# Initial credits on the residual-statistics and final-output semaphores, with their wait values shifted

A Trainium2 kernel in raw Bass, reviewed for correctness before it was run.

## The reference

~~~python
import numpy as np
import jax
import jax.numpy as jnp
def _softmax(x, axis=-1):
    return jax.nn.softmax(x, axis=axis)
def _gelu(x):
    return jax.nn.gelu(x, approximate=True)
def _silu(x):
    return jax.nn.silu(x)
def _sigmoid(x):
    return jax.nn.sigmoid(x)
def _layernorm(x, axis=-1, eps=1e-05):
    m = jnp.mean(x, axis=axis, keepdims=True)
    v = jnp.var(x, axis=axis, keepdims=True)
    return (x - m) / jnp.sqrt(v + eps)
def _scatter_add(tgt, idx, src, axis=0):
    return tgt.at[idx].add(src)
def _segment_sum(src, seg, n):
    return jax.ops.segment_sum(src, seg, n)
kernel_name = 'mk_sandwich_d2_jaxref_r8_deec10'
def setup_inputs(seed: int=0):
    np.random.seed(seed)
    _w = jnp.asarray
    def _L0_attn_setup():
        import jax, jax.numpy as jnp
        import numpy as np
        D_MODEL, D_STATE, HEAD_DIM, EXPAND, K, N_GROUPS = (128, 128, 64, 2, 4, 1)
        D_INNER = EXPAND * D_MODEL
        N_HEADS = D_INNER // HEAD_DIM
        D_PROJ = 2 * D_INNER + 2 * N_GROUPS * D_STATE + N_HEADS
        EPS = 1e-06
        def _silu(v):
            return v * jax.nn.sigmoid(v)
        key = jax.random.key(seed)
        ks = jax.random.split(key, 8)
        B, L = (2, 256)
        x = jax.random.normal(ks[0], (B, L, D_MODEL), dtype=jnp.float32)
        norm_w = jnp.ones((D_MODEL,), jnp.float32)
        in_proj_w = jax.random.normal(ks[1], (D_PROJ, D_MODEL), jnp.float32) * D_MODEL ** (-0.5)
        conv_w = jax.random.normal(ks[2], (D_INNER, 1, K), jnp.float32) * K ** (-0.5)
        conv_b = jnp.zeros((D_INNER,), jnp.float32)
        A_log = jnp.log(jax.random.uniform(ks[3], (N_HEADS,)) * 15.0 + 1.0)
        D = jnp.ones((N_HEADS,), jnp.float32)
        dt_bias = jnp.log(jax.random.uniform(ks[4], (N_HEADS,)) * 0.099 + 0.001)
        out_proj_w = jax.random.normal(ks[5], (D_MODEL, D_INNER), jnp.float32) * D_INNER ** (-0.5)
        return {'x': x, 'norm_w': norm_w, 'in_proj_w': in_proj_w, 'conv_w': conv_w, 'conv_b': conv_b, 'A_log': A_log, 'D': D, 'dt_bias': dt_bias, 'out_proj_w': out_proj_w}
    _L0_attn_in = _L0_attn_setup()
    def _L0_ffn_setup():
        import jax, jax.numpy as jnp
        import numpy as np
        TOP_K = 2
        EPS = 1e-09
        key = jax.random.key(seed)
        ks = jax.random.split(key, 6)
        B, T, D, H, E = (4, 256, 128, 256, 8)
        x = jax.random.normal(ks[0], (B, T, D), dtype=jnp.float32)
        Wg = jax.random.normal(ks[1], (E, D), dtype=jnp.float32) * 0.02
        W1 = jax.random.normal(ks[2], (E, 2 * H, D), dtype=jnp.float32) * 0.02
        b1 = jax.random.normal(ks[3], (E, 2 * H), dtype=jnp.float32) * 0.02
        Wo = jax.random.normal(ks[4], (D, H), dtype=jnp.float32) * 0.02
        bo = jax.random.normal(ks[5], (D,), dtype=jnp.float32) * 0.02
        return {'x': x, 'Wg': Wg, 'W1': W1, 'b1': b1, 'Wo': Wo, 'bo': bo}
    _L0_ffn_in = _L0_ffn_setup()
    def _L1_attn_setup():
        import jax, jax.numpy as jnp
        import numpy as np
        DIM = 128
        G = 32
        QK = 128
        HID = 256
        NUM_BUCKETS = 32
        MAX_DIST = 128
        BIAS_SCALE = QK ** 0.5
        LN_EPS = 1e-05
        def t5_rel_bias(rel_table):
            pos = jnp.arange(G)
            rel = pos[None, :] - pos[:, None]
            n = jnp.maximum(-rel, 0)
            max_exact = NUM_BUCKETS // 2
            is_small = n < max_exact
            ln_ratio = np.log(MAX_DIST / max_exact)
            val_large = max_exact + (jnp.log(jnp.maximum(n, 1).astype(jnp.float32) / max_exact) / ln_ratio * (NUM_BUCKETS - max_exact)).astype(jnp.int32)
            val_large = jnp.minimum(val_large, NUM_BUCKETS - 1)
            bucket = jnp.where(is_small, n, val_large)
            return rel_table[bucket] * BIAS_SCALE
        key = jax.random.key(seed)
        ks = jax.random.split(key, 10)
        s = 0.02
        return {'x': jax.random.normal(ks[0], (4, 512, DIM), dtype=jnp.float32), 'ln_w': jnp.ones((DIM,), jnp.float32), 'ln_b': jnp.zeros((DIM,), jnp.float32), 'Wh': jax.random.normal(ks[1], (DIM, 2 * HID), jnp.float32) * s, 'bh': jnp.zeros((2 * HID,), jnp.float32), 'Wqk': jax.random.normal(ks[2], (DIM, QK), jnp.float32) * s, 'bqk': jnp.zeros((QK,), jnp.float32), 'qk_w': jax.random.normal(ks[3], (4, QK), jnp.float32) * s + 1.0, 'qk_b': jnp.zeros((4, QK), jnp.float32), 'rel_table': jax.random.normal(ks[4], (NUM_BUCKETS,), jnp.float32) * s, 'Wout': jax.random.normal(ks[5], (HID, DIM), jnp.float32) * s, 'bout': jnp.zeros((DIM,), jnp.float32)}
    _L1_attn_in = _L1_attn_setup()
    def _L1_ffn_setup():
        import jax, jax.numpy as jnp
        import numpy as np
        DIM = 128
        HIDDEN = 384
        SCALE = 1.0 / 127.0
        def _dequant(w_int, dtype):
            return w_int.astype(dtype) * jnp.asarray(SCALE, dtype)
        key = jax.random.key(seed)
        k_x, k_g, k_u, k_d = jax.random.split(key, 4)
        x = jax.random.normal(k_x, (4, 256, DIM), dtype=jnp.float32)
        w_gate = jax.random.randint(k_g, (HIDDEN, DIM), -127, 128, dtype=jnp.int32)
        w_up = jax.random.randint(k_u, (HIDDEN, DIM), -127, 128, dtype=jnp.int32)
        w_down = jax.random.randint(k_d, (DIM, HIDDEN), -127, 128, dtype=jnp.int32)
        return {'x': x, 'w_gate': w_gate, 'w_up': w_up, 'w_down': w_down}
    _L1_ffn_in = _L1_ffn_setup()
    _d = {'L0_attn_x': _L0_attn_in['x'], 'L0_attn_norm_w': _L0_attn_in['norm_w'], 'L0_attn_in_proj_w': _L0_attn_in['in_proj_w'], 'L0_attn_conv_w': _L0_attn_in['conv_w'], 'L0_attn_conv_b': _L0_attn_in['conv_b'], 'L0_attn_A_log': _L0_attn_in['A_log'], 'L0_attn_D': _L0_attn_in['D'], 'L0_attn_dt_bias': _L0_attn_in['dt_bias'], 'L0_attn_out_proj_w': _L0_attn_in['out_proj_w'], 'L0_ffn_Wg': _L0_ffn_in['Wg'], 'L0_ffn_W1': _L0_ffn_in['W1'], 'L0_ffn_b1': _L0_ffn_in['b1'], 'L0_ffn_Wo': _L0_ffn_in['Wo'], 'L0_ffn_bo': _L0_ffn_in['bo'], 'L1_attn_ln_w': _L1_attn_in['ln_w'], 'L1_attn_ln_b': _L1_attn_in['ln_b'], 'L1_attn_Wh': _L1_attn_in['Wh'], 'L1_attn_bh': _L1_attn_in['bh'], 'L1_attn_Wqk': _L1_attn_in['Wqk'], 'L1_attn_bqk': _L1_attn_in['bqk'], 'L1_attn_qk_w': _L1_attn_in['qk_w'], 'L1_attn_qk_b': _L1_attn_in['qk_b'], 'L1_attn_rel_table': _L1_attn_in['rel_table'], 'L1_attn_Wout': _L1_attn_in['Wout'], 'L1_attn_bout': _L1_attn_in['bout'], 'L1_ffn_w_gate': _L1_ffn_in['w_gate'], 'L1_ffn_w_up': _L1_ffn_in['w_up'], 'L1_ffn_w_down': _L1_ffn_in['w_down']}
    _x0 = _d['L0_attn_x']
    _d['L0_attn_x'] = jax.random.normal(jax.random.fold_in(jax.random.key(seed), 1), (8, 512, 128), dtype=_x0.dtype)
    del _x0
    return _d
def reference(L0_attn_x, L0_attn_norm_w, L0_attn_in_proj_w, L0_attn_conv_w, L0_attn_conv_b, L0_attn_A_log, L0_attn_D, L0_attn_dt_bias, L0_attn_out_proj_w, L0_ffn_Wg, L0_ffn_W1, L0_ffn_b1, L0_ffn_Wo, L0_ffn_bo, L1_attn_ln_w, L1_attn_ln_b, L1_attn_Wh, L1_attn_bh, L1_attn_Wqk, L1_attn_bqk, L1_attn_qk_w, L1_attn_qk_b, L1_attn_rel_table, L1_attn_Wout, L1_attn_bout, L1_ffn_w_gate, L1_ffn_w_up, L1_ffn_w_down):
    def _L0_attn_ref(x, norm_w, in_proj_w, conv_w, conv_b, A_log, D, dt_bias, out_proj_w):
        import jax, jax.numpy as jnp
        import numpy as np
        D_MODEL, D_STATE, HEAD_DIM, EXPAND, K, N_GROUPS = (128, 128, 64, 2, 4, 1)
        D_INNER = EXPAND * D_MODEL
        N_HEADS = D_INNER // HEAD_DIM
        D_PROJ = 2 * D_INNER + 2 * N_GROUPS * D_STATE + N_HEADS
        EPS = 1e-06
        def _silu(v):
            return v * jax.nn.sigmoid(v)
        Bsz, L, _ = x.shape
        residual = x
        xn = x * jax.lax.rsqrt(jnp.mean(x * x, axis=-1, keepdims=True) + EPS) * norm_w
        proj = xn @ in_proj_w.T
        i = 0
        z = proj[..., i:i + D_INNER]
        i += D_INNER
        x_ssm = proj[..., i:i + D_INNER]
        i += D_INNER
        bc = N_GROUPS * D_STATE
        Bm = proj[..., i:i + bc].reshape(Bsz, L, N_GROUPS, D_STATE)
        i += bc
        Cm = proj[..., i:i + bc].reshape(Bsz, L, N_GROUPS, D_STATE)
        i += bc
        dt_raw = proj[..., i:i + N_HEADS]
        xc = jnp.transpose(x_ssm, (0, 2, 1))
        xc = jax.lax.conv_general_dilated(xc, conv_w, window_strides=(1,), padding=[(K - 1, 0)], dimension_numbers=('NCH', 'OIH', 'NCH'), feature_group_count=D_INNER)
        xc = xc + conv_b[None, :, None]
        x_conv = _silu(jnp.transpose(xc, (0, 2, 1)))
        dt = jax.nn.softplus(dt_raw + dt_bias)
        dA = jnp.exp(-jnp.exp(A_log)[None, None, :] * dt)
        x_heads = x_conv.reshape(Bsz, L, N_HEADS, HEAD_DIM)
        dt_x = dt[..., None] * x_heads
        group_idx = jnp.arange(N_HEADS) // (N_HEADS // N_GROUPS)
        Bg = Bm[:, :, group_idx, :]
        Cg = Cm[:, :, group_idx, :]
        def step(h, inp):
            dA_t, dtx_t, B_t, C_t = inp
            h = h * dA_t[..., None, None] + dtx_t[..., None] * B_t[:, :, None, :]
            y_t = jnp.einsum('bhpn,bhn->bhp', h, C_t)
            return (h, y_t)
        h0 = jnp.zeros((Bsz, N_HEADS, HEAD_DIM, D_STATE), jnp.float32)
        xs = (jnp.moveaxis(dA, 1, 0).astype(jnp.float32), jnp.moveaxis(dt_x, 1, 0).astype(jnp.float32), jnp.moveaxis(Bg, 1, 0).astype(jnp.float32), jnp.moveaxis(Cg, 1, 0).astype(jnp.float32))
        _, y = jax.lax.scan(step, h0, xs)
        y = jnp.moveaxis(y, 0, 1).astype(x.dtype)
        y = y + D[None, None, :, None] * x_heads
        y = y.reshape(Bsz, L, D_INNER) * _silu(z)
        return residual + y @ out_proj_w.T
    def _L0_ffn_ref(x, Wg, W1, b1, Wo, bo):
        import jax, jax.numpy as jnp
        import numpy as np
        TOP_K = 2
        EPS = 1e-09
        E = Wg.shape[0]
        gate_logits = jnp.einsum('btd,ed->bte', x, Wg)
        gate_scores = jax.nn.softmax(gate_logits, axis=-1)
        topk_val, topk_idx = jax.lax.top_k(gate_scores, TOP_K)
        topk_val = topk_val / (topk_val.sum(axis=-1, keepdims=True) + EPS)
        comb = (jax.nn.one_hot(topk_idx, E, dtype=x.dtype) * topk_val[..., None]).sum(axis=-2)
        out = jnp.zeros_like(x)
        for e in range(E):
            h = jnp.einsum('btd,hd->bth', x, W1[e]) + b1[e]
            a, b = jnp.split(h, 2, axis=-1)
            g = a * jax.nn.sigmoid(b)
            eo = jnp.einsum('bth,dh->btd', g, Wo) + bo
            out = out + eo * comb[..., e:e + 1]
        return out
    def _L1_attn_ref(x, ln_w, ln_b, Wh, bh, Wqk, bqk, qk_w, qk_b, rel_table, Wout, bout):
        import jax, jax.numpy as jnp
        import numpy as np
        DIM = 128
        G = 32
        QK = 128
        HID = 256
        NUM_BUCKETS = 32
        MAX_DIST = 128
        BIAS_SCALE = QK ** 0.5
        LN_EPS = 1e-05
        def t5_rel_bias(rel_table):
            pos = jnp.arange(G)
            rel = pos[None, :] - pos[:, None]
            n = jnp.maximum(-rel, 0)
            max_exact = NUM_BUCKETS // 2
            is_small = n < max_exact
            ln_ratio = np.log(MAX_DIST / max_exact)
            val_large = max_exact + (jnp.log(jnp.maximum(n, 1).astype(jnp.float32) / max_exact) / ln_ratio * (NUM_BUCKETS - max_exact)).astype(jnp.int32)
            val_large = jnp.minimum(val_large, NUM_BUCKETS - 1)
            bucket = jnp.where(is_small, n, val_large)
            return rel_table[bucket] * BIAS_SCALE
        b, n, _ = x.shape
        g = G
        ng = n // g
        mu = jnp.mean(x, -1, keepdims=True)
        var = jnp.var(x, -1, keepdims=True)
        normed = (x - mu) * jax.lax.rsqrt(var + LN_EPS) * ln_w + ln_b
        hv = jax.nn.silu(normed @ Wh + bh)
        v, gate = jnp.split(hv, 2, axis=-1)
        qk = jax.nn.silu(normed @ Wqk + bqk)
        qk4 = qk[..., None, :] * qk_w + qk_b
        quad_q, lin_q, quad_k, lin_k = [qk4[..., h, :] for h in range(4)]
        grp = lambda t: t.reshape(b, ng, g, t.shape[-1])
        quad_q, quad_k, lin_q, lin_k, vg = map(grp, (quad_q, quad_k, lin_q, lin_k, v))
        sim = jnp.einsum('bgid,bgjd->bgij', quad_q, quad_k) / g
        sim = sim + t5_rel_bias(rel_table)
        attn = jnp.square(jax.nn.relu(sim))
        causal_mask = jnp.triu(jnp.ones((g, g), bool), 1)
        attn = jnp.where(causal_mask, 0.0, attn)
        quad_out = jnp.einsum('bgij,bgje->bgie', attn, vg)
        lin_kv = jnp.einsum('bgnd,bgne->bgde', lin_k, vg) / g
        lin_kv = jnp.cumsum(lin_kv, axis=1)
        lin_kv = jnp.pad(lin_kv, ((0, 0), (1, 0), (0, 0), (0, 0)))[:, :-1]
        lin_out = jnp.einsum('bgde,bgnd->bgne', lin_kv, lin_q)
        out = gate * (quad_out + lin_out).reshape(b, n, HID)
        return out @ Wout + bout + x
    def _L1_ffn_ref(x, w_gate, w_up, w_down):
        import jax, jax.numpy as jnp
        import numpy as np
        DIM = 128
        HIDDEN = 384
        SCALE = 1.0 / 127.0
        def _dequant(w_int, dtype):
            return w_int.astype(dtype) * jnp.asarray(SCALE, dtype)
        wg = _dequant(w_gate, x.dtype)
        wu = _dequant(w_up, x.dtype)
        wd = _dequant(w_down, x.dtype)
        gate = jnp.einsum('bsd,hd->bsh', x, wg)
        up = jnp.einsum('bsd,hd->bsh', x, wu)
        h = jax.nn.silu(gate) * up
        return jnp.einsum('bsh,dh->bsd', h, wd)
    x = L0_attn_x
    x = x + _layernorm(_L0_attn_ref(_layernorm(x, axis=-1), L0_attn_norm_w, L0_attn_in_proj_w, L0_attn_conv_w, L0_attn_conv_b, L0_attn_A_log, L0_attn_D, L0_attn_dt_bias, L0_attn_out_proj_w), axis=-1)
    x = x + _layernorm(_L0_ffn_ref(_layernorm(x, axis=-1), L0_ffn_Wg, L0_ffn_W1, L0_ffn_b1, L0_ffn_Wo, L0_ffn_bo), axis=-1)
    x = x + _layernorm(_L1_attn_ref(_layernorm(x, axis=-1), L1_attn_ln_w, L1_attn_ln_b, L1_attn_Wh, L1_attn_bh, L1_attn_Wqk, L1_attn_bqk, L1_attn_qk_w, L1_attn_qk_b, L1_attn_rel_table, L1_attn_Wout, L1_attn_bout), axis=-1)
    x = x + _layernorm(_L1_ffn_ref(_layernorm(x, axis=-1), L1_ffn_w_gate, L1_ffn_w_up, L1_ffn_w_down), axis=-1)
    return x
_drawn_inputs = setup_inputs
def setup_inputs(seed=0):
    import zlib
    import numpy as np
    out = dict(_drawn_inputs(seed))
    spreads = {'L0_attn_norm_w': (1.0, 0.2),
     'L0_attn_conv_b': (0.0, 0.1),
     'L0_attn_D': (1.0, 0.2),
     'L1_attn_ln_w': (1.0, 0.6),
     'L1_attn_ln_b': (0.0, 0.8),
     'L1_attn_bh': (0.0, 0.8),
     'L1_attn_bqk': (0.0, 2.0),
     'L1_attn_qk_b': (0.0, 2.0),
     'L1_attn_bout': (0.0, 0.8)}
    factors = {'L1_attn_Wh': 8.0,
     'L1_attn_Wqk': 8.0,
     'L1_attn_qk_w': 64.0,
     'L1_attn_rel_table': 64.0,
     'L1_attn_Wout': 8.0}
    for name, (base, spread) in spreads.items():
        noise = np.random.default_rng([zlib.crc32(name.encode()), seed]).standard_normal(out[name].shape)
        drawn = base * np.exp(spread * noise) if base else spread * noise
        out[name] = jnp.asarray(drawn.astype(out[name].dtype))
    for name, factor in factors.items():
        out[name] = (out[name] * factor).astype(out[name].dtype)
    return out
~~~

## The kernel before

This version passed the check below.

Parts that the change does not touch are left out, as marked.

~~~python
import concourse.bass as bass
from concourse import mybir
from contextlib import ExitStack
ALU = mybir.AluOpType
ACT = mybir.ActivationFunctionType
AX = mybir.AxisListType
F32 = mybir.dt.float32
F32R = mybir.dt.float32r
BF16 = mybir.dt.bfloat16
I32 = mybir.dt.int32
U32 = mybir.dt.uint32
P = 128
SEQS, TOK = 8, 512
CH = TOK // P
NT = SEQS * CH
HEADS, HD = 4, 64
INNER = HEADS * HD
EXPERTS, HID = 8, 256
GROUP = 32
FFN = 384
LN_EPS, RMS_EPS, TOP_EPS = 1e-5, 1e-6, 1e-9
FAR = -1e30
GATE_AT = (0, 1, 6, 12, 13, 15, 16, 17, 18, 20, 23, 24)
GATE_STEPS = 26
# ... lines 25 to 27 left out
BUCKETS = t5_buckets()
def build(nc, x_in, vectors, rows, in_wT, W1T, b1, squares, W4, b4, Wff, out):
    ctx = ExitStack()
    with ctx:
        def sb(name, shape, dt=F32):
            return ctx.enter_context(nc.sbuf_tensor(name, shape, dt))
        def sem(name):
            return ctx.enter_context(nc.semaphore(name))
        X = sb("X", [P, SEQS, CH, P])
        RES = sb("RES", [P, SEQS, CH, P])
        res_shift = sb("res_shift", [P, SEQS, CH])
        res_rstd = sb("res_rstd", [P, SEQS, CH])
        ps = ctx.enter_context(nc.psum_tensor("ps", [P, 8, 512], F32))
# ... lines 41 to 58 left out
        w1 = RES[:].rearrange("p s c d -> p s (c d)")
        w1_hi = sb("w1_hi", [P, EXPERTS, 512], F32R)
        w1_lo = sb("w1_lo", [P, EXPERTS, 512], F32R)
        wg_parts = sb("wg_parts", [P, 2, EXPERTS], F32R)
        wg_hi, wg_lo = wg_parts[:, 0], wg_parts[:, 1]
        columns = sb("columns", [P, 23])
        normw, convb, dskip, lnw, lnb = (columns[:, a:b] for a, b in ((0, 1), (9, 11), (11, 13), (13, 14), (14, 15)))
        convw = columns[:, 1:9].rearrange("p (h k) -> p h k", h=2)
        qkw, qkb = columns[:, 15:19], columns[:, 19:23]
        shared = sb("shared", [P, 296])
        alog, dtb, table = shared[:, 0:4], shared[:, 4:8], shared[0:GROUP, 8:40]
        bo_rows, bout_rows = shared[:, 40:168], shared[:, 168:296]
        out_weights = sb("out_weights", [P, 6, P])
        w_out, w_o, w_att = (out_weights[:, 2 * k:2 * k + 2] for k in range(3))
        w4 = sb("w4", [P, 648])
        wg = w4[:, 640:648]
        w4s = sb("w4s", [P, 640])
        w4_hi = sb("w4_hi", [P, 640], F32R)
        w4_lo = sb("w4_lo", [P, 640], F32R)
        b4r = sb("b4r", [1, 640])
        lnb_avg = sb("lnb_avg", [P, P])
        shifted = sb("shifted", [GROUP, 65])
        wffn = sb("wffn", [P, 3 * FFN])
        wffn_i = wffn[:].bitcast(I32)
        wff, wdn = wffn[:, 0:2 * FFN], wffn[:, 2 * FFN:].rearrange("p (m n) -> p m n", m=3)
        wff_hi = sb("wff_hi", [P, 2 * FFN], F32R)
        wff_lo = sb("wff_lo", [P, 2 * FFN], F32R)
        ZT_hi = [sb(f"ZT_hi{k}", [P, TOK], F32R) for k in range(2)]
        ZT_lo = [sb(f"ZT_lo{k}", [P, TOK], F32R) for k in range(2)]
        Z = sb("Z", [P, CH, P])
        add = sb("add", [P, CH, P])
        stats_t = sb("stats_t", [P, CH, 6])
        mv = sb("mv", [P, CH, 2])
        vars_t = sb("vars_t", [P, 2, CH])
        rstds = sb("rstds", [P, 2, CH])
        negmean = sb("negmean", [P, CH])
        prod = sb("prod", [P, CH])
        shift = sb("shift", [P, CH])
        credit = sb("credit", [1, 2])
        z1 = sb("z1", [P, CH, P])
        rstats_t = sb("rstats_t", [P, CH, 6])
        rmv = sb("rmv", [P, CH, 2])
        rvar = sb("rvar", [P, CH])
        rnegmean = sb("rnegmean", [P, CH])
        scratch = nc.dram_tensor("rel_scratch", [GROUP * 65], F32, kind="Internal").ap()
        parts_scratch = nc.dram_tensor("parts_scratch", [P * 3 * P], BF16, kind="Internal").ap()
        early = ExitStack()
        def sb(name, shape, dt=F32):
            return early.enter_context(nc.sbuf_tensor(name, shape, dt))
        x_shift = sb("x_shift", [P, SEQS, CH])
        x_rstd = sb("x_rstd", [P, SEQS, CH])
        XT_hi = sb("XT_hi", [P, SEQS, TOK], F32R)
        XT_lo = sb("XT_lo", [P, SEQS, TOK], F32R)
        NC = NT * HEADS
        cpartsT = sb("cpartsT", [P, 3, P], BF16)
        dt_t, ecum_t, etail_t, dec_t = (sb(n, [P, SEQS, CH, HEADS]) for n in ("dt_t", "ecum_t", "etail_t", "dec_t"))
        expA = sb("expA", [P, HEADS])
        parts = sb("parts", [P, NT, P], BF16)
        headrows = sb("headrows", [P, HEADS, P], BF16)
        headrows_neg = sb("headrows_neg", [P, HEADS, P], BF16)
        work = sb("work", [P, 8, TOK])
        b1r = work[0:1]
        u = work[:, 0:2]
        xc = [work[:, 2:4], work[:, 4:6]]
        gz = [work[:, 6:8], sb("gz1", [P, 2, TOK])[:]]
        Bf = sb("Bf", [P, TOK])
        Cf = [sb(f"Cf{k}", [P, TOK]) for k in range(2)]
        taps = [sb("taps", [P, TOK])[:], add[:].rearrange("p c d -> p (c d)"), Z[:].rearrange("p c d -> p (c d)")]
        St = sb("St", [P, INNER])
        Sd = sb("Sd", [P, INNER])
        tails = sb("tails", [P, 8, P])
        ytok = tails[:, 0:4].rearrange("p (k c) d -> p k (c d)", k=2)
        yf = tails[:, 4:8].rearrange("p (k c) d -> p k c d", k=2)
        sm = tails
        assert NC == P
        dtx = sb("dtx", [P, 2, INNER])
        wdtx = sb("wdtx", [P, INNER])
# ... lines 136 to 140 left out
        def sb(name, shape, dt=F32):
            return ctx.enter_context(nc.sbuf_tensor(name, shape, dt))
# ... lines 143 to 171 left out
        parts_written, rows_moved, out_stored = sem("parts_written"), sem("rows_moved"), sem("out_stored")
        zT_stashed = [sem(f"zT_stashed{k}") for k in range(2)]
        add_made, x_new, stats_made, mv_made, scale_made, z_made = (
            sem(n) for n in ("add_made", "x_new", "stats_made", "mv_made", "scale_made", "z_made"))
        zT_made, hi_made, lo_made = sem("zT_made"), sem("hi_made"), sem("lo_made")
        pool_step = sem("pool_step")
        res_made, rstats_made, rmv_made, rrstd_made = (
            sem(n) for n in ("res_made", "rstats_made", "rmv_made", "rrstd_made"))
        fold_made, folded, w1hi_made, w1lo_made, dt_made = (
            sem(n) for n in ("fold_made", "folded", "w1hi_made", "w1lo_made", "dt_made"))
        step_v, step_a = sem("step_v"), sem("step_a")
        expA_made, cum_in_psum, cum_copied, parts_made, partsT_in_psum, shifted_made, wlo_made, resD_made = (
            sem(n) for n in ("expA_made", "cum_in_psum", "cum_copied", "parts_made", "partsT_in_psum", "shifted_made",
                             "wlo_made", "resD_made"))
        xs_made, ladd_made, x_final = sem("xs_made"), sem("ladd_made"), sem("x_final")
        taps_made, conv2_made = sem("A_taps"), sem("A_conv2")
        early_loaded, waited, resA_made = sem("early_loaded"), sem("waited"), sem("resA_made")
        proj_made, tap_made, conv_made, bc_made, th_made, xc_made, tz_made, gz_made = (
            sem("A_" + n) for n in ("proj", "tap", "conv", "bc", "th", "xc", "tz", "gz"))
        G_made, T_made, D_made, E_made, M_made, dtx_made, btok_made, wdtx_made = (
            sem("A_" + n) for n in ("G", "T", "D", "E", "M", "dtx", "btok", "wdtx"))
        Y_made, y1_made, y_made, S_made, sd_made, st_made, YT_made, yf_made, yg_made, out_made, z1_made = (
            sem("A_" + n) for n in ("Y", "y1", "y", "S", "sd", "st", "YT", "yf", "yg", "out", "z1"))
        h_made, sig_made, g_made, half_made, acc_made, accT_in_psum, accT_made, moe_made = (
            sem("B_" + n) for n in ("h", "sig", "g", "half", "acc", "accTp", "accT", "moe"))
        logits_made, gate_v, gate_a = sem("B_logits"), sem("B_gate_v"), sem("B_gate_a")
        cproj_made, cact_made, var_made, s1_made, s2_made, lkT_made, lkt_made, att_made = (
            sem("C_" + n) for n in ("proj", "act", "var", "s1", "s2", "lkT", "lkt", "att"))
        kv_made, kvs_made, o_made, og_made, cout_made, cz_made, czb_made = (
            sem("C_" + n) for n in ("kv", "kvs", "o", "og", "out", "cz", "czb"))
        gu_made, sg_made, hf_made, dn_made = (
            sem("D_" + n) for n in ("gu", "sg", "hf", "dn"))
        block = ctx.enter_context(nc.Block())
        def cols(c):
            return slice(c * P, (c + 1) * P)
        NEARLY, NLOADS = 4, 4
        BCREDIT = 4
        DCREDIT = 3
        GATE_BANKS, UP_BANKS = (0, 4, 3), (1, 2, 6)
        EARLY_D = 2
        def wait_apart(engine, semaphore, value):
            engine.wait_ge(semaphore, value).then_inc(waited, 1)
        @block.sync
        def _(sp):
            def x_pair(j):
                sp.dma_start(X[:].rearrange("p (j two) c d -> p j (two c) d", two=2)[:, j],
                             x_pairs[j].rearrange("(c p) d -> p c d", p=P)).then_inc(x_loaded, 16)
            def w1_pair(j):
                sp.dma_start(w1.rearrange("p (j two) n -> p j two n", two=2)[:, j],
                             w1_pairs[j].rearrange("e p n -> p e n")).then_inc(w1_loaded, 16)
            def stash(i, par):
                sp.wait_ge(hi_made, i + 1)
                sp.dma_start(XT_hi[:, i, :].bitcast(F32), ZT_hi[par][:].bitcast(F32)).then_inc(zT_stashed[par], 16)
                wait_apart(sp, lo_made, i + 1)
                sp.dma_start(XT_lo[:, i, :].bitcast(F32), ZT_lo[par][:].bitcast(F32)).then_inc(zT_stashed[par], 16)
            x_pairs = x_in.rearrange("(j two) t d -> j (two t) d", two=2)
            w1_pairs = W1T.rearrange("(j two) p n -> j two p n", two=2)
            def next_x(j):
                sp.wait_ge(x_loaded, 16 * j)
                x_pair(j)
            def next_w1(j):
                sp.wait_ge(w1_loaded, 16 * j)
                w1_pair(j)
            x_pair(0)
            for dst, src in ((columns[:], vectors), (w_in[:], in_wT), (shared[:], rows.to_broadcast([P, 296])),
                             (b1r.rearrange("p e n -> p (e n)"), b1)):
                sp.dma_start(dst, src).then_inc(early_loaded, 16)
            w1_pair(0)
            next_x(1)
            next_w1(1)
            next_x(2)
            for dst, src in ((out_weights[:], squares.rearrange("k p n -> p k n")), (w4[:], W4), (b4r[:], b4),
                             (wffn_i, Wff)):
                sp.dma_start(dst, src).then_inc(weights_loaded, 16)
            stash(0, 0)
            next_w1(2)
            stash(1, 1)
            next_x(3)
            next_w1(3)
            with sp.Fori(2, SEQS - 1, 2) as i:
                stash(i, 0)
                stash(i + 1, 1)
            sp.wait_ge(fillers, 1)
            sp.wait_ge(parts_made, 6)
            sp.dma_start(parts_scratch.rearrange("(p q n) -> p q n", q=3, n=P), cpartsT[:]).then_inc(parts_written, 16)
            sp.wait_ge(parts_written, 16)
            sp.dma_start(parts[0:3 * HEADS, :, :], parts_scratch.rearrange("(t r n) -> r t n", r=3 * HEADS, n=P))\
              .then_inc(rows_moved, 16)
            sp.wait_ge(shifted_made, 2 + len(set(BUCKETS[16:])))
            sp.dma_start(scratch.rearrange("(p n) -> p n", n=65), shifted[:]).then_inc(rel_written, 16)
            sp.wait_ge(rel_written, 16)
            sp.wait_ge(fillers, 1)
            for g in range(P // GROUP):
                sp.dma_start(near[GROUP * g:GROUP * (g + 1), GROUP * g:GROUP * (g + 1)],
                             scratch[0:GROUP * 64].rearrange("(p n) -> p n", n=64)[:, 0:GROUP])\
                  .then_inc(rel_loaded, 16)
            with sp.Fori(0, SEQS) as i:
                sp.wait_ge(x_final, i + 1)
                sp.dma_start(out[i].rearrange("(c p) d -> p c d", p=P), X[:, i]).then_inc(out_stored, 16)
            sp.wait_ge(out_stored, 16 * SEQS)
        STEPS, STEPS_RES = (4, 4, 5, 3), 3
        @block.gpsimd
        def _(pool):
            pool.memset(ident[:], 0.0).then_inc(set_g, 1)
            pool.memset(negavg[:], -1.0 / P).then_inc(set_g, 1)
            pool.memset(avgrow[:], 1.0 / P).then_inc(set_g, 1)
            pool.memset(mhalf[:], -0.5).then_inc(set_g, 1)
            pool.memset(allneg[:], -1.0).then_inc(set_g, 1)
            pool.wait_ge(set_g, 5)
            pool.affine_select(out=ident[:], in_=ident[:], compare_op=ALU.not_equal, fill=1.0, base=0,
                               pattern=[[-1, P]], channel_multiplier=1).then_inc(consts, 1)
            pool.affine_select(out=cumneg[:], in_=allneg[:], compare_op=ALU.is_ge, fill=0.0, base=0,
                               pattern=[[1, P]], channel_multiplier=-1).then_inc(consts, 1)
            pool.iota(iota8i[:], pattern=[[1, EXPERTS]], base=0, channel_multiplier=0).then_inc(consts, 1)
            pool.wait_ge(consts, 3)
            pool.tensor_copy(iota8[:], iota8i[:]).then_inc(consts, 1)
            pool.tensor_copy(identb[:], ident[:]).then_inc(consts, 1)
            def scales(stage, i, done):
                n = stage * SEQS + i
                twice = stage in (0, 2)
                k = 2 if twice else 1
                wait_apart(pool, mv_made, (n + 1) * CH)
                wait_apart(pool, scale_made, n)
                if twice:
                    wait_apart(pool, xs_made, 2 * (i if stage == 0 else SEQS + i))
                m, v = mv[:, :, 0], mv[:, :, 1]
                pool.tensor_scalar(negmean[:], m, -1.0, None, ALU.mult).then_inc(pool_step, 1)
                pool.tensor_scalar(vars_t[:, 0], v, LN_EPS, None, ALU.add).then_inc(pool_step, 1)
                if twice:
                    eps2 = RMS_EPS if stage == 0 else LN_EPS
                    pool.tensor_scalar(vars_t[:, 1], v, 1.0 + eps2, LN_EPS * eps2, ALU.mult, ALU.add)\
                        .then_inc(pool_step, 1)
                pool.wait_ge(pool_step, done + k + 1)
                pool.wait_ge(z_made, n * CH)
                pool.tensor_tensor(rstds[:, 0:k], vars_t[:, 0:k], mhalf[:, 0:k], ALU.pow).then_inc(pool_step, 1)
                done = done + k + 2
                pool.wait_ge(pool_step, done)
                if stage in (0, 3):
                    pool.tensor_tensor(shift[:], negmean[:], rstds[:, k - 1], ALU.mult).then_inc(scale_made, 1)
                else:
                    pool.tensor_tensor(prod[:], negmean[:], rstds[:, k - 1], ALU.mult).then_inc(pool_step, 1)
                    done = done + 1
                    wait_apart(pool, pool_step, done)
                    pool.tensor_scalar(shift[:], prod[:], 1.0, None, ALU.add).then_inc(scale_made, 1)
                if twice:
                    pool.tensor_copy(x_rstd[:, i, :], rstds[:, 0]).then_inc(xs_made, 1)
                    pool.tensor_tensor(x_shift[:, i, :], negmean[:], rstds[:, 0], ALU.mult).then_inc(xs_made, 1)
                return done
            def res_scales(stage, i, done):
                n = (stage - 1) * SEQS + i
                wait_apart(pool, rmv_made, (n + 1) * CH)
                wait_apart(pool, rrstd_made, n)
                pool.tensor_scalar(rnegmean[:], rmv[:, :, 0], -1.0, None, ALU.mult).then_inc(pool_step, 1)
                pool.tensor_scalar(rvar[:], rmv[:, :, 1], LN_EPS, None, ALU.add).then_inc(pool_step, 1)
                wait_apart(pool, pool_step, done + 2)
                pool.tensor_tensor(res_rstd[:, i, :], rvar[:], mhalf[:, 0], ALU.pow).then_inc(pool_step, 1)
                wait_apart(pool, pool_step, done + 3)
                pool.tensor_tensor(res_shift[:, i, :], rnegmean[:], res_rstd[:, i, :], ALU.mult).then_inc(rrstd_made, 1)
                return done + STEPS_RES
            done = scales(0, 0, 0)
            pool.wait_ge(set_a, 2)
            pool.tensor_tensor(w_dt[:, 1], w_in[:, 768:772], w_dt[:, 0].bitcast(F32), ALU.subtract).then_inc(wlo_made, 1)
            pool.tensor_tensor(w_in_lo[:], w_in[:], w_in_hi[:].bitcast(F32), ALU.subtract).then_inc(wlo_made, 1)
            with pool.Fori(1, SEQS) as i:
                scales(0, i, i * STEPS[0])
            done = SEQS * STEPS[0]
            pool.memset(parts[:].bitcast(F32), 0.0).then_inc(set_g, 1)
            pool.memset(headrows[:], 1.0).then_inc(set_g, 1)
            pool.memset(far4[:], 0.0).then_inc(set_g, 1)
            pool.wait_ge(set_g, 8)
            pool.affine_select(out=headrows[:], in_=headrows[:], compare_op=ALU.is_ge, fill=0.0, base=0,
                               pattern=[[-3, HEADS], [0, P]], channel_multiplier=1).then_inc(set_g, 1)
            pool.affine_select(out=far4[:], in_=far4[:], compare_op=ALU.is_ge, fill=FAR, base=0,
                               pattern=[[0, HEADS], [1, P]], channel_multiplier=-1).then_inc(set_g, 1)
            pool.wait_ge(set_g, 10)
            pool.affine_select(out=headrows[:], in_=headrows[:], compare_op=ALU.is_ge, fill=0.0, base=2,
                               pattern=[[3, HEADS], [0, P]], channel_multiplier=-1).then_inc(set_g, 1)
            pool.wait_ge(set_g, 11)
            pool.tensor_scalar(headrows_neg[:], headrows[:], -1.0, None, ALU.mult).then_inc(set_g, 1)
            pool.wait_ge(set_g, 12)
            pool.memset(near[:], FAR).then_inc(fillers, 1)
            pool.memset(before[:], 1.0 / GROUP).then_inc(fillers, 1)
            pool.wait_ge(fillers, 2)
            for g in range(P // GROUP):
                pool.memset(before[GROUP * g:GROUP * (g + 1), 0:GROUP * (g + 1)], 0.0).then_inc(fillers, 1)
            pool.wait_ge(fillers, 2 + P // GROUP)
            def decayedA(i, c):
                pool.wait_ge(dtx_made, i * CH + c + 1)
                pool.wait_ge(S_made, i * 3 + c)
                pool.tensor_tensor(wdtx[:].rearrange("p (h d) -> p h d", h=HEADS),
# ... lines 362 to 460 left out
            def lastD(i):
                pool.wait_ge(ladd_made, (i + 1) * CH)
                pool.tensor_tensor(X[:, i], X[:, i], last_add[:], ALU.add).then_inc(x_final, 1)
            def stageD(i, done, first=0, last=False):
                if not last and first < 2:
                    done = scales(3, i + 2, done)
                if first < 1:
                    lastD(i - 2)
                if first < 2:
                    done = res_scales(4, i - 1, done)
                return done
            both = STEPS[3] + STEPS_RES
            done = stageD(0, done, first=2)
            done = stageD(1, done, first=1)
            with pool.Fori(2, SEQS - 2) as i:
                stageD(i, done + (i - 2) * both)
            done += (SEQS - 4) * both
            done = stageD(SEQS - 2, done, last=True)
            done = stageD(SEQS - 1, done, last=True)
            res_scales(4, SEQS - 1, done)
            lastD(SEQS - 2)
        @block.scalar
        def _(act):
            def hi(stage, i, par, free, value):
                act.wait_ge(zT_made, stage * SEQS + i + 1)
                if free is not None:
                    act.wait_ge(free, value)
                act.activation(ZT_hi[par][:], bank(5), ACT.Copy).then_inc(hi_made, 1)
            def z(stage, i, tiles=range(CH)):
                n = stage * SEQS + i
                if tiles[0] == 0:
                    wait_apart(act, scale_made, n + 1)
                    wait_apart(act, zT_made, n)
                k = 1 if stage in (0, 2) else 0
                for c in tiles:
                    act.activation(Z[:, c], X[:, i, c], ACT.Identity, bias=shift[:, c:c + 1],
                                   scale=rstds[:, k, c:c + 1]).then_inc(z_made, 1)
            def residual(stage, i, tiles=range(CH)):
                n = (stage - 1) * SEQS + i
                if tiles[0] == 0:
                    wait_apart(act, rrstd_made, n + 1)
                    wait_apart(act, x_new, n)
                for c in tiles:
                    act.activation(add[:, c], RES[:, i, c], ACT.Identity, bias=res_shift[:, i, c:c + 1],
                                   scale=res_rstd[:, i, c:c + 1]).then_inc(add_made, 1)
            def input_z(i, c, made):
                act.activation(z1[:, c], X[:, i, c], ACT.Identity, bias=x_shift[:, i, c:c + 1],
                               scale=x_rstd[:, i, c:c + 1]).then_inc(made, 1)
            act.wait_ge(early_loaded, 16 * NEARLY)
            act.activation(expA[:], alog[:], ACT.Exp).then_inc(expA_made, 1)
            act.wait_ge(set_v, 1)
            act.activation(w_in_hi[:], w_in[:], ACT.Copy).then_inc(set_a, 1)
            act.activation(w_dt[:, 0], w_in[:, 768:772], ACT.Copy).then_inc(set_a, 1)
            def w1_part(i):
                wait_apart(act, folded, i + 1)
                act.activation(w1_hi[:, i, :], w1[:, i, :], ACT.Copy).then_inc(w1hi_made, 1)
            def stage0(i, par, first=False, last=False):
                if not first:
                    act.wait_ge(dt_made, i - 1)
                hi(0, i, par, None if first else zT_stashed[par], (i - par) * 16)
                if not last:
                    z(0, i + 1)
                w1_part(i)
            z(0, 0)
            for par in range(2):
                stage0(par, par, first=True)
            with act.Fori(2, SEQS - 3, 2) as i:
                stage0(i, 0)
                stage0(i + 1, 1)
            stage0(SEQS - 2, 0)
            stage0(SEQS - 1, 1, last=True)
            act.wait_ge(step_v, 2)
            act.activation(sm[:, 1], sm[:, 0], ACT.Abs).then_inc(step_a, 1)
            act.wait_ge(step_a, 1)
            act.activation(sm[:, 2], sm[:, 1], ACT.Exp, scale=-1.0).then_inc(step_a, 1)
            def tapA(i, half):
                act.wait_ge(proj_made, i * 6 + half + 1)
                act.wait_ge(xc_made, i * 2)
                act.activation(u[:, half], bank(half), ACT.Identity, bias=convb[:, half:half + 1],
# ... lines 540 to 744 left out
            with act.Fori(2, SEQS - 3, 2) as i:
                stageD(i, 0)
                stageD(i + 1, 1)
            stageD(SEQS - 2, 0, last=1)
            stageD(SEQS - 1, 1, last=2)
            residD(SEQS - 1)
        @block.vector
        def _(dve):
            def apart(semaphore, value):
                wait_apart(dve, semaphore, value)
            def stats(stage, i):
                bn_stats(stage, i)
                bn_aggr(stage, i)
            def bn_stats(stage, i):
                n = stage * SEQS + i
                apart(mv_made, n * CH)
                if stage > 0:
                    apart(x_new, n - SEQS + 1)
                for c in range(CH):
                    dve.bn_stats(stats_t[:, c], X[:, i, c]).then_inc(stats_made, 1)
            def bn_aggr(stage, i):
                n = stage * SEQS + i
                apart(stats_made, (n + 1) * CH)
                apart(scale_made, n)
                for c in range(CH):
                    dve.bn_aggr(mv[:, c], stats_t[:, c]).then_inc(mv_made, 1)
            def x_add(stage, i):
                n = (stage - 1) * SEQS + i
                dve.wait_ge(add_made, (n + 1) * CH)
                dve.tensor_tensor(X[:, i], X[:, i], add[:], ALU.add).then_inc(x_new, 1)
            def lo(stage, i, par):
                dve.wait_ge(hi_made, stage * SEQS + i + 1)
                dve.tensor_tensor(ZT_lo[par][:], bank(5), ZT_hi[par][:].bitcast(F32), ALU.subtract).then_inc(lo_made, 1)
            def rstats(stage, i):
                rbn_stats(stage, i)
                rbn_aggr(stage, i)
            def rbn_stats(stage, i):
                n = (stage - 1) * SEQS + i
                apart(rmv_made, n * CH)
                if stage == 1:
                    apart(resA_made, (i + 1) * CH)
                elif stage < 4:
                    apart(res_made, n - SEQS + 1)
                else:
                    apart(resD_made, i + 1)
                for c in range(CH):
                    dve.bn_stats(rstats_t[:, c], RES[:, i, c]).then_inc(rstats_made, 1)
            def rbn_aggr(stage, i):
                n = (stage - 1) * SEQS + i
                apart(rstats_made, (n + 1) * CH)
                apart(rrstd_made, n)
                for c in range(CH):
                    dve.bn_aggr(rmv[:, c], rstats_t[:, c]).then_inc(rmv_made, 1)
            dve.memset(credit[:, 0:1], 0.0).then_inc(g_made, BCREDIT)
            dve.memset(credit[:, 1:2], 0.0).then_inc(hf_made, DCREDIT)
            dve.wait_ge(x_loaded, 16)
            stats(0, 0)
            dve.wait_ge(early_loaded, 16 * NEARLY)
            dve.tensor_scalar(w_in[:], w_in[:], normw[:], None, ALU.mult).then_inc(set_v, 1)
            stats(0, 1)
            def w1lo(i):
                dve.wait_ge(w1hi_made, i + 1)
                dve.tensor_tensor(w1_lo[:, i, :], w1[:, i, :], w1_hi[:, i, :].bitcast(F32), ALU.subtract)\
                   .then_inc(w1lo_made, 1)
            def stage0(i, par, first=False, last=False):
                if not last:
                    if par == 0:
                        dve.wait_ge(x_loaded, (i + 4) * 8)
                    stats(0, i + 2)
                lo(0, i, par)
                if not first:
                    w1lo(i - 1)
                dve.wait_ge(fold_made, i + 1)
                dve.tensor_tensor(w1[:, i, :], w1[:, i, :], bank(par), ALU.add).then_inc(folded, 1)
            stage0(0, 0, first=True)
            stage0(1, 1)
            with dve.Fori(2, SEQS - 3, 2) as i:
                stage0(i, 0)
                stage0(i + 1, 1)
            dve.tensor_scalar(convw[:], convw[:], 0.5, None, ALU.mult).then_inc(set_v, 1)
            dve.tensor_scalar(convb[:], convb[:], 0.5, None, ALU.mult).then_inc(set_v, 1)
            def other_weights():
                dve.wait_ge(weights_loaded, 16 * NLOADS)
                dve.tensor_scalar(w_out[:], w_out[:], 0.5, None, ALU.mult).then_inc(set_v, 1)
                dve.tensor_scalar(w4s[:], w4[:, 0:640], lnw[:], None, ALU.mult).then_inc(set_v, 1)
                dve.tensor_scalar(lnb_avg[:], allneg[:], lnb[:], -1.0 / P, ALU.mult, ALU.mult).then_inc(set_v, 1)
                dve.memset(shifted[:], 0.0).then_inc(shifted_made, 1)
                dve.wait_ge(shifted_made, 1)
                root = float(P) ** 0.5
                dve.tensor_scalar(shifted[:, 0:16], table[:, 0:16], root, None, ALU.mult).then_inc(shifted_made, 1)
                for k in sorted(set(BUCKETS[16:])):
                    first, many = BUCKETS.index(k), BUCKETS.count(k)
                    dve.tensor_scalar(shifted[:, first:first + many], table[:, k:k + 1].to_broadcast([GROUP, many]),
                                      root, None, ALU.mult).then_inc(shifted_made, 1)
# ... lines 839 to 1002 left out
            def gateB(i, par, part):
# ... lines 1004 to 1018 left out
                elif part == 1:
                    after()
                    step(dve.tensor_tensor(lg[:], lg[:], sides[:, :, 1], ALU.add))
                    apart(gate_v, g[0])
                    for c in range(CH):
                        step(dve.max(top[:, c], lg[:, c]))
# ... lines 1025 to 1076 left out
            GATE_PLACES = [(2, 4), (2, 5), (2, 6), (2, 7), (3, 0), (3, 1), (3, 2), (3, 3), (3, 4), (3, 5), (3, 6), (3, 7)]
# ... lines 1078 to 1155 left out
                x_add(*nxt)
                dve.wait_ge(att_made, i * 4 + 3)
                dve.tensor_tensor(at[:, 0], at[:, 0], at[:, 1], ALU.add).then_inc(att_made, 1)
                bn_stats(*nxt)
                if not first:
                    residC(i - 1)
                bn_aggr(*nxt)
                if not last:
                    variants(i + 1, 1 - par)
                if not first:
                    rstats(3, i - 1)
                if last:
                    for m in range(EARLY_D):
                        gatedD(0, m, 0)
                for half in range(2):
                    dve.wait_ge(o_made, i * 2 + half + 1)
                    dve.wait_ge(cact_made, i * 5 + 3 + half)
                    dve.wait_ge(cout_made, i)
                    dve.tensor_tensor(og[:, half], bank(6 + half), gt[par][:, half], ALU.mult).then_inc(og_made, 1)
                lo(*nxt, par)
            variants(0, 0)
            lo(2, 1, 1)
            residB(SEQS - 1, 1, range(CH), True)
            rstats(2, SEQS - 1)
            dve.wait_ge(fillers, 7)
            stageC(0, 0, (2, 2), first=True)
            with dve.Fori(1, SEQS - 4, 2) as i:
                stageC(i, 1, (2, i + 2))
                stageC(i + 1, 0, (2, i + 3))
            stageC(SEQS - 3, 1, (2, SEQS - 1))
            stageC(SEQS - 2, 0, (3, 0))
            stageC(SEQS - 1, 1, (3, 1), last=True)
            x_add(3, 2)
            bn_stats(3, 2)
            residC(SEQS - 1)
            bn_aggr(3, 2)
            rstats(3, SEQS - 1)
            def lastD(i):
                apart(rrstd_made, 3 * SEQS + i + 1)
                apart(x_final, i)
                for c in range(CH):
                    dve.tensor_scalar(last_add[:, c], RES[:, i, c], res_rstd[:, i, c:c + 1], res_shift[:, i, c:c + 1],
                                      ALU.mult, ALU.add).then_inc(ladd_made, 1)
            def stageD(i, par, first=0, last=0):
                for m in range(3):
                    if m == 0 and first < 2 and last < 1:
                        x_add(3, i + 2)
                    if first < 1:
                        dve.wait_ge(dn_made, i - 1)
                    if first < 2 or m >= EARLY_D:
                        gatedD(i, m, par)
                    if m == 0 and first < 2 and last < 1:
                        bn_stats(3, i + 2)
                    if m == 1 and first < 2 and last < 1:
                        bn_aggr(3, i + 2)
                if first < 2 and last < 2:
                    lo(3, i + 1, 1 - par)
                if first < 1:
                    lastD(i - 2)
                if first < 2:
                    rstats(4, i - 1)
            stageD(0, 0, first=2)
            stageD(1, 1, first=1)
            with dve.Fori(2, SEQS - 3, 2) as i:
                stageD(i, 0)
                stageD(i + 1, 1)
            stageD(SEQS - 2, 0, last=1)
            stageD(SEQS - 1, 1, last=2)
            rstats(4, SEQS - 1)
            lastD(SEQS - 2)
            lastD(SEQS - 1)
            dve.wait_ge(ladd_made, SEQS * CH)
            dve.wait_ge(x_final, SEQS - 1)
            dve.tensor_tensor(X[:, SEQS - 1], X[:, SEQS - 1], last_add[:], ALU.add).then_inc(x_final, 1)
        @block.tensor
        def _(pe):
            def split3(dst, lhs, rhs, start=True, stop=True):
                (lh, ll), (rh, rl) = lhs, rhs
                pe.matmul(dst, lh, rh, start=start, stop=False)
                pe.matmul(dst, lh, rl, start=False, stop=False)
                return pe.matmul(dst, ll, rh, start=False, stop=stop)
            def zT(stage, i, free, value):
                n = stage * SEQS + i
                pe.wait_ge(z_made, (n + 1) * CH)
                pe.wait_ge(lo_made, n)
                if free is not None:
                    pe.wait_ge(free, value)
                for c in range(CH):
                    ins = pe.transpose(bank(5)[:, cols(c)], Z[:, c], ident[:])
                ins.then_inc(zT_made, 1)
            def zt(par, c=None):
                part = slice(0, TOK) if c is None else cols(c)
                return ZT_hi[par][:, part], ZT_lo[par][:, part]
            pe.wait_ge(consts, 5)
            def stage0(i, par):
                zT(0, i, None, None)
                pe.wait_ge(w1_loaded, (i + 2) * 8 if par == 0 else (i + 1) * 8)
                pe.wait_ge(early_loaded, 16 * NEARLY)
                pe.wait_ge(folded, max(i - 1, 0) if isinstance(i, int) else i - 1)
                pe.matmul(bank(par), negavg[:], w1[:, i, :], start=True, stop=False)
                pe.matmul(bank(par), avgrow[:], b1r[:, i, :], start=False, stop=True).then_inc(fold_made, 1)
                pe.wait_ge(lo_made, i + 1)
                pe.wait_ge(wlo_made, 2)
                for c in range(CH):
                    dst = bank(2)[:, 0:2 * NC].rearrange("p (s c r) -> p s c r", s=SEQS, c=CH)[:, i, c]
                    zh, zl = zt(par, c)
                    pe.matmul(dst[:, 0:2 * HEADS], zh, w_dt[:].rearrange("p k h -> p (k h)"), start=True, stop=False,
                              skip_group_check=True)
                    ins = pe.matmul(dst[:, 0:HEADS], zl, w_dt[:, 0], start=False, stop=True, skip_group_check=True)
                ins.then_inc(dt_made, 1)
            for par in range(2):
# ... lines 1267 to 1277 left out
            PROJ = [256, 384, 512, 640, 0, 128]
# ... lines 1279 to 1564 left out
_INS = ["x", "vectors", "rows", "in_wT", "W1T", "b1", "squares", "W4", "b4", "Wff"]
def kernel(L0_attn_x, L0_attn_norm_w, L0_attn_in_proj_w, L0_attn_conv_w, L0_attn_conv_b, L0_attn_A_log, L0_attn_D,
# ... lines 1567 to 1596 left out
    for name in _INS:
        a = np.ascontiguousarray(arrays[name])
        in_map[f"in_{name}"] = a
        args.append(nc.dram_tensor(f"in_{name}", a.shape, mybir.dt.from_np(a.dtype), kind="ExternalInput").ap())
    out = nc.dram_tensor("out", (SEQS, TOK, P), F32, kind="ExternalOutput").ap()
# ... lines 1602 to 1604 left out
~~~

## The change

The change gives `rmv_made`, `rrstd_made` and `x_final` a starting value of `LCREDIT = 1`, in the way `g_made` and `hf_made` already receive `BCREDIT` and `DCREDIT`. The Vector engine adds the credits with three one-element memsets at its start, into a `credit` tensor widened to five columns. Each wait on the three semaphores is raised by `LCREDIT`, so the first waits name a positive count and every wait still stands for the same event as before.

~~~diff
--- before.py
+++ after.py
@@ -93,9 +93,9 @@
         rstds = sb("rstds", [P, 2, CH])
         negmean = sb("negmean", [P, CH])
         prod = sb("prod", [P, CH])
         shift = sb("shift", [P, CH])
-        credit = sb("credit", [1, 2])
+        credit = sb("credit", [1, 5])
         z1 = sb("z1", [P, CH, P])
         rstats_t = sb("rstats_t", [P, CH, 6])
         rmv = sb("rmv", [P, CH, 2])
         rvar = sb("rvar", [P, CH])
@@ -206,8 +206,9 @@
             return slice(c * P, (c + 1) * P)
         NEARLY, NLOADS = 4, 4
         BCREDIT = 4
         DCREDIT = 3
+        LCREDIT = 1
         GATE_BANKS, UP_BANKS = (0, 4, 3), (1, 2, 6)
         EARLY_D = 2
         def wait_apart(engine, semaphore, value):
             engine.wait_ge(semaphore, value).then_inc(waited, 1)
@@ -265,9 +266,9 @@
                 sp.dma_start(near[GROUP * g:GROUP * (g + 1), GROUP * g:GROUP * (g + 1)],
                              scratch[0:GROUP * 64].rearrange("(p n) -> p n", n=64)[:, 0:GROUP])\
                   .then_inc(rel_loaded, 16)
             with sp.Fori(0, SEQS) as i:
-                sp.wait_ge(x_final, i + 1)
+                sp.wait_ge(x_final, i + 1 + LCREDIT)
                 sp.dma_start(out[i].rearrange("(c p) d -> p c d", p=P), X[:, i]).then_inc(out_stored, 16)
             sp.wait_ge(out_stored, 16 * SEQS)
         STEPS, STEPS_RES = (4, 4, 5, 3), 3
         @block.gpsimd
@@ -318,10 +319,10 @@
                     pool.tensor_tensor(x_shift[:, i, :], negmean[:], rstds[:, 0], ALU.mult).then_inc(xs_made, 1)
                 return done
             def res_scales(stage, i, done):
                 n = (stage - 1) * SEQS + i
-                wait_apart(pool, rmv_made, (n + 1) * CH)
-                wait_apart(pool, rrstd_made, n)
+                wait_apart(pool, rmv_made, (n + 1) * CH + LCREDIT)
+                wait_apart(pool, rrstd_made, n + LCREDIT)
                 pool.tensor_scalar(rnegmean[:], rmv[:, :, 0], -1.0, None, ALU.mult).then_inc(pool_step, 1)
                 pool.tensor_scalar(rvar[:], rmv[:, :, 1], LN_EPS, None, ALU.add).then_inc(pool_step, 1)
                 wait_apart(pool, pool_step, done + 2)
                 pool.tensor_tensor(res_rstd[:, i, :], rvar[:], mhalf[:, 0], ALU.pow).then_inc(pool_step, 1)
@@ -497,9 +498,9 @@
                                    scale=rstds[:, k, c:c + 1]).then_inc(z_made, 1)
             def residual(stage, i, tiles=range(CH)):
                 n = (stage - 1) * SEQS + i
                 if tiles[0] == 0:
-                    wait_apart(act, rrstd_made, n + 1)
+                    wait_apart(act, rrstd_made, n + 1 + LCREDIT)
                     wait_apart(act, x_new, n)
                 for c in tiles:
                     act.activation(add[:, c], RES[:, i, c], ACT.Identity, bias=res_shift[:, i, c:c + 1],
                                    scale=res_rstd[:, i, c:c + 1]).then_inc(add_made, 1)
@@ -779,9 +780,9 @@
                 rbn_stats(stage, i)
                 rbn_aggr(stage, i)
             def rbn_stats(stage, i):
                 n = (stage - 1) * SEQS + i
-                apart(rmv_made, n * CH)
+                apart(rmv_made, n * CH + LCREDIT)
                 if stage == 1:
                     apart(resA_made, (i + 1) * CH)
                 elif stage < 4:
                     apart(res_made, n - SEQS + 1)
@@ -791,13 +792,16 @@
                     dve.bn_stats(rstats_t[:, c], RES[:, i, c]).then_inc(rstats_made, 1)
             def rbn_aggr(stage, i):
                 n = (stage - 1) * SEQS + i
                 apart(rstats_made, (n + 1) * CH)
-                apart(rrstd_made, n)
+                apart(rrstd_made, n + LCREDIT)
                 for c in range(CH):
                     dve.bn_aggr(rmv[:, c], rstats_t[:, c]).then_inc(rmv_made, 1)
             dve.memset(credit[:, 0:1], 0.0).then_inc(g_made, BCREDIT)
             dve.memset(credit[:, 1:2], 0.0).then_inc(hf_made, DCREDIT)
+            dve.memset(credit[:, 2:3], 0.0).then_inc(rmv_made, LCREDIT)
+            dve.memset(credit[:, 3:4], 0.0).then_inc(rrstd_made, LCREDIT)
+            dve.memset(credit[:, 4:5], 0.0).then_inc(x_final, LCREDIT)
             dve.wait_ge(x_loaded, 16)
             stats(0, 0)
             dve.wait_ge(early_loaded, 16 * NEARLY)
             dve.tensor_scalar(w_in[:], w_in[:], normw[:], None, ALU.mult).then_inc(set_v, 1)
@@ -1190,10 +1194,10 @@
             residC(SEQS - 1)
             bn_aggr(3, 2)
             rstats(3, SEQS - 1)
             def lastD(i):
-                apart(rrstd_made, 3 * SEQS + i + 1)
-                apart(x_final, i)
+                apart(rrstd_made, 3 * SEQS + i + 1 + LCREDIT)
+                apart(x_final, i + LCREDIT)
                 for c in range(CH):
                     dve.tensor_scalar(last_add[:, c], RES[:, i, c], res_rstd[:, i, c:c + 1], res_shift[:, i, c:c + 1],
                                       ALU.mult, ALU.add).then_inc(ladd_made, 1)
             def stageD(i, par, first=0, last=0):
@@ -1224,9 +1228,9 @@
             rstats(4, SEQS - 1)
             lastD(SEQS - 2)
             lastD(SEQS - 1)
             dve.wait_ge(ladd_made, SEQS * CH)
-            dve.wait_ge(x_final, SEQS - 1)
+            dve.wait_ge(x_final, SEQS - 1 + LCREDIT)
             dve.tensor_tensor(X[:, SEQS - 1], X[:, SEQS - 1], last_add[:], ALU.add).then_inc(x_final, 1)
         @block.tensor
         def _(pe):
             def split3(dst, lhs, rhs, start=True, stop=True):
~~~

## The check

The check is the build for the chip, then a run in the instruction-level simulator with its race detector on. The run must end, and the outputs must be finite and agree with the reference within bounds. The ways it can end:

A. it passes
B. a data race: two accesses to the same memory (SBUF, PSUM or DRAM) that nothing orders, a PSUM bank conflict among them
C. a semaphore race: a wait that different increments can meet, or an increment or clear that is not ordered with a wait and can change what the wait sees
D. deadlock or hang: instructions wait on each other for ever, whether the build finds the cycle, the simulator stops, or the run times out
E. NaN or inf turns up in an output or on the way
F. wrong values: finite, but they differ from the reference by more than the check allows
G. a read of memory that was never written or still holds another tile's data, or an access out of bounds
H. the build refuses the kernel: no space, an operand or instruction that the hardware rules do not allow, or a check of the builder such as low-precision accumulation
I. the chip stops the program with an error

## The review, before the run

The arithmetic and the data are untouched. What can break is semaphore counting, the ordering of increments that come from two engines, and the small allocation change.

**rmv_made.** Only the Vector engine increments it: the credit, then four `bn_aggr` per item.
- `rbn_stats` waits `n * CH + LCREDIT`, which for n=0 is 1, met by the credit alone.
- `res_scales` waits `(n + 1) * CH + LCREDIT`, which for n=0 is 5 (credit plus four). For stage 4, i=7, n=31 it is 129.
- The total is 1 + 32*4 = 129. The count is exact, and no wait is met one `bn_aggr` early.

**rrstd_made.** The credit comes from the Vector engine and the other 32 increments from GpSimd, so the two sources need an order.
- GpSimd's first `res_scales` waits `rrstd_made, n + LCREDIT` = 1 before its own first increment, so credit precedes increment.
- On the Vector side, `rbn_aggr` for n=0 also waits for 1 before any `bn_aggr`. GpSimd cannot have incremented by then, because it needs `rmv_made` at 5.
- `residual` waits `n + 1 + LCREDIT`, which for n=0 is 2: credit plus GpSimd's first.
- `lastD(7)` waits 24+7+1+1 = 33, and the total is 33.

**x_final.** The sources are the Vector credit, seven GpSimd increments (`lastD(0)` to `lastD(6)`) and one last Vector increment.
- The Vector `lastD(0)` waits `i + LCREDIT` = 1 before it raises `ladd_made`. GpSimd's `lastD(0)` waits `ladd_made` at 4, so the credit precedes the first GpSimd increment.
- `lastD(7)` needs 8 = 1 + 7. GpSimd reaches it: its loop does `lastD(0..3)`, the two peeled calls do 4 and 5, and the tail does 6.
- The last Vector add waits `SEQS - 1 + LCREDIT` = 8 and makes 9. The sync loop's waits run from 2 to 9, so each store still follows its own add, and the final store is reached.

**Buffers behind these semaphores.**
- `rstats_t` and `rmv` are reused only after the same `bn_aggr` or `res_scales` as before.
- - `residual` and the Vector `lastD` still read `res_rstd` and `res_shift` only after their own `rrstd_made` increment.
- `last_add` is rewritten only after GpSimd's previous add.
- No protected interval has shrunk: every threshold and every count moved by one together.

**Deadlock.** The credits are issued before the Vector engine's first wait, `dve.wait_ge(x_loaded, 16)`, so nothing can block them. The stage D loops keep their order: `rstats(4, i - 1)` runs one `stageD` call before the `lastD` that needs it. `lastD(i - 2)` in the rolled loop gives wait values from 1 upward.

**Memory.** `credit` is `[1, 5]`. The memsets write columns 0 to 4 once each, with no overlap and no reader. The tensor grows from 8 to 20 bytes per partition. The Trainium skill's SBUF page gives about 208 KiB usable per partition, and the visible tensors alone come to roughly 190 KiB, so space is not lavish. Twelve bytes, or none if allocations are rounded up, should still fit. A shift by a multiple of four keeps fp32 operands and the `parts` bitcast aligned.

**Loop expressions.** The new values add a constant to an affine value of the loop variable, as existing waits do.

**Timing.** Three tiny memsets run while the first input load is still in flight, so later overlap should barely change.

**Numerics and reads.** No operand or matmul changes, and no new location is read.

**Least trust.** `rrstd_made` and `x_final` are now incremented by two engines near their start, which leans on the chains above. A second doubt is a wait on one of the three names in the omitted lines. An unshifted one would be met an item early for `rrstd_made` or `x_final`, and one `bn_aggr` early for `rmv_made`. Every visible occurrence is shifted: one in sync, two in `res_scales`, one in `residual`, two in the `rbn_*` helpers, two in the Vector `lastD`, and one at the final add. The visible code reaches these semaphores through shared helpers, which makes a stray wait unlikely.

Chances: A 80%, B 4%, C 7%, D 4%, E 0.5%, F 1%, G 0.5%, H 2.5%, I 0.5%.

Forecast: A

## The result

The version passed the check.

## Which parts matter

Each of these was run through the same check:

- the change without its part at lines 322 to 501 (from `wait_apart(pool, rmv_made, (n + 1) * CH)`) of the kernel before: failed with a data race ("RaceCondition: Single-core race (core 0) / READ(rmv) without proper synchronization with prior op WRITE(rmv) which is DVE instruction #210, but this READ is only synchronized with DVE instructions through #209. / Prior Instruction I-4438 : DVE BNStatsAggregate out=[dt.float32@rmv_set+6:[[8, 128], [1, 2]]] in=[dt.float32@rstats_t_set+18:[[24, 128], [1, 6]]]  update:S[rmv_made]++1")
- the change without its part at lines 795 to 800 (from `apart(rrstd_made, n)`) of the kernel before: deadlocked ("DeadlockException: Deadlock detected! / simulate(): machine quiescent with 6 timeline(s) still parked — deadlock: /   core 0 I-1612: parked on SemWait { wait: SyncWait { sync_type: semaphore, id: 163, ant_name: Some("A_D"), wait_mode: sem_ge_reg, wait_value: None, wait_reg: Some("Activation_tmp_1609") }, receive_overhead_ns: 4 }")

## Why

The change adds one to the count of three semaphores and one to every visible wait on them. It holds because the two sides move together and the credits come before any wait that needs them.

**rmv_made.** Its visible increments are all from the Vector engine: one credit, then four per item from `dve.bn_aggr(mv...)`'s residual twin, `dve.bn_aggr(rmv[:, c], rstats_t[:, c]).then_inc(rmv_made, 1)`. After item n the value is 4(n+1)+1. GpSimd's `wait_apart(pool, rmv_made, (n + 1) * CH + LCREDIT)` asks for exactly that, so all four columns of `rmv` are written before `rnegmean` and `rvar` read them.

The first run with a part left out shows the slip. It reverts both GpSimd waits and the one in `residual`. The `rmv_made` wait then asks for 4(n+1), which is reached when only three of the item's four aggregates are done. The detector reports a read of `rmv` against a `BNStatsAggregate` writing `rmv_set+6`. Each column of `rmv` holds two floats, so offset 6 is column 3, the fourth aggregate. The message says synchronization reaches instruction #209 while the write is #210, which is short by one.

**The credits.** The second run leaves out the three memsets, and with them the shift in `rbn_aggr`. `rbn_stats` still waits `rmv_made` at `n * CH + LCREDIT`, which is 1 for n=0. In the visible lines only residual aggregates could raise it then. In code order that wait stands before the `bn_stats` that raise `rstats_made`, and the first aggregate waits `rstats_made` at 4. The Vector engine therefore waits for an increment of its own that lies behind the wait. The run deadlocked with six timelines parked. The one quoted is Activation on `A_D`, and the lines that link it to the Vector engine are left out. In the whole version the memsets stand before `dve.wait_ge(x_loaded, 16)`, the engine's first visible wait, so nothing holds them back.

**rrstd_made.** The Vector engine adds the credit and GpSimd adds 32. GpSimd waits `n + LCREDIT`, which is 1 for n=0, before its first increment, so the credit is always counted first. `residual` waits `n + 1 + LCREDIT`, which is 2 for n=0. Unshifted, the credit alone would meet it, before `res_rstd` and `res_shift` are written. That slip alone is not run; in the first run it was reverted with the rest, and the reported race was the one on `rmv`.

**x_final.** It receives one credit, seven GpSimd adds and a last Vector add, 9 in all. The Vector `lastD(0)` waits for `i + LCREDIT` = 1 before raising `ladd_made`, and GpSimd's first add waits `ladd_made` at 4, so the credit is first here too. Sync waits run from 2 to 9. The final add waits 8 and makes 9. An unshifted sync wait would let a store of `X[:, i]` start one add early (not run).

**Allocation.** `credit` grows to five columns, each written once and read by no visible line. The build accepted it.

**Not settled.** The shifts in sync, `rbn_stats`, the Vector `lastD` and the final add were not left out one at a time. The first run reverts three waits together, so it proves the need for the `rmv_made` shift and says nothing separate about the other two.

## On a chip

The simulator pass does not show how the chip takes dense semaphore increments from several engines. The Trainium skill's VectorE page warns of a trn2 event-accel deadlock from them, and this kernel has many already; the change adds three at the start, and nothing shown measures their effect.

## The review in hindsight

The forecast was right. The step that decided it was the count on each semaphore against its waits: "`res_scales` waits `(n + 1) * CH + LCREDIT`, which for n=0 is 5 (credit plus four)." It also stated what an unshifted wait would do, "one `bn_aggr` early for `rmv_made`", and the first run with a part left out failed in just that way, short by the fourth aggregate.

Its check that "The credits are issued before the Vector engine's first wait" closed the other danger; the run without the credits deadlocked. For the two semaphores fed by two engines it went beyond totals and named the wait that puts the credit ahead of GpSimd's first increment. Its list of nine shifted waits agrees with the diff.

## What to carry to other kernels

When a semaphore gets a starting credit and its waits are to stand for the same events as before, move every wait on it by the same amount, on every engine. A consumer's wait left behind is met early by the amount of the credit, which here left GpSimd's read of `rmv` unordered with the fourth aggregate; a raised wait without its credit can make an engine wait for itself. Issue the credit before any wait that needs it, and where another engine also increments the semaphore, find the wait that orders the two.
